# A change to a kernel

A Trainium2 kernel in Tile for eight cores. Each change is traced through the code before it is run; then its result is given, and at the end why.

## The inputs

From the reference program:

~~~python
kernel_name = 'mk_macaron_d2_jaxref_r8_5faf2a'
~~~

The reference program's inputs, by name, type and shape, before any split over the cores:

~~~text
L0_attn_x: bfloat16 [4, 512, 128]
L0_attn_W_DQ: bfloat16 [128, 32]
L0_attn_W_UQ: bfloat16 [32, 128]
L0_attn_W_QR: bfloat16 [32, 64]
L0_attn_W_DKV: bfloat16 [128, 32]
L0_attn_W_UK: bfloat16 [32, 128]
L0_attn_W_UV: bfloat16 [32, 128]
L0_attn_W_KR: bfloat16 [128, 4]
L0_attn_W_O: bfloat16 [128, 128]
L0_ffn_router_w: bfloat16 [128, 8]
L0_ffn_expert_bias: bfloat16 [8]
L0_ffn_w1: bfloat16 [8, 128, 128]
L0_ffn_w2: bfloat16 [8, 128, 128]
L0_ffn_w3: bfloat16 [8, 128, 128]
L0_ffn_sw1: bfloat16 [128, 128]
L0_ffn_sw2: bfloat16 [128, 128]
L0_ffn_sw3: bfloat16 [128, 128]
L1_attn_gate_W: bfloat16 [1152, 128]
L1_attn_value_W: bfloat16 [128, 128]
L1_attn_gamma: bfloat16 [128]
L1_attn_beta: bfloat16 [128]
L1_ffn_W_in: bfloat16 [2040, 128]
L1_ffn_b_in: bfloat16 [2040]
L1_ffn_W_out: bfloat16 [128, 2040]
~~~

## The kernel

This version passes the check below. Parts that the changes do not touch are left out, as marked.

~~~python
import numpy as np
import ml_dtypes
import concourse.bass as bass
from concourse import mybir
F32 = mybir.dt.float32
BF16 = mybir.dt.bfloat16
I32 = mybir.dt.int32
ALU = mybir.AluOpType
ACTF = mybir.ActivationFunctionType
AX = mybir.AxisListType
GROUPS = [list(range(8))]
SHIFTS = (0, -32, -16, -4, -1, 1, 4, 16, 32)
BIG = float(2 ** 20)
SCALE = float(1.0 / np.sqrt(np.float32(12.0)))
HALO = 32
LIM = 76.0 ** 2
def input_shard_spec():
    return {"L0_attn_x": (("core_a", "core_b"), None, None)}
def _tables():
    inv = 10000.0 ** (-np.arange(0, 4, 2, dtype=np.float64) / 4)
    pos = np.arange(512, dtype=np.float64)
    ang = pos[:, None] * inv
# ... lines 23 to 34 left out
    for order in ((3, 0, 2, 1), (2, 1, 0, 0)):
        q = np.concatenate([blk(tq, k) for k in order[:2]], 1)
        k_ = np.concatenate([blk(tk, k) for k in order], 1)
        rope.append(np.tile(np.concatenate([q, k_], 1), (4, 1)))
# ... lines 39 to 43 left out
    def anc(n):
        out = []
        while n > 0:
            p = (n - 1) // 2
            out.append((p, (n - 1) % 2))
            n = p
        return out
# ... lines 51 to 64 left out
    sel = np.stack([np.tile([1.0, 0.0], (128, 1)), np.tile([0.0, 1.0], (128, 1))])
# ... lines 66 to 69 left out
        masks.append(np.concatenate([np.concatenate(r, 1) for r in lay], 1))
# ... lines 71 to 78 left out
def kernel(tc, ins, outs):
# ... lines 80 to 88 left out
    pid = nc.partition_id()
    hid = pid % 2
    V, A, G, PE = nc.vector, nc.scalar, nc.gpsimd, nc.tensor
    def nosync(later, earlier):
        tc.add_manual_dep(
            later.ins, earlier.ins.name,
            mybir.DependencyInfo(mybir.DependencyClass.NoSync, mybir.DependencyReason.DATA),
            reason="psum group order",
        )
# ... lines 98 to 102 left out
    ):
        def wt(shape, dt, name):
            return wp.tile(shape, dt, name=name)
        def bank(shape, dt, name):
            return bp.tile(shape, dt, name=name, tag="bk")
        def st(shape, dt, name, bufs=4):
            return sp.tile(shape, dt, name=name, tag=name.split("@")[0], bufs=bufs)
# ... lines 110 to 120 left out
        ident = const[:, 0:128]
# ... lines 122 to 132 left out
        def wload(t, n, e0):
            nc.sync.dma_start(out=t[:, e0:e0 + 4, :], in_=ins["L0_ffn_w" + n][e0:e0 + 4, :, :].rearrange("e d h -> d e h"))
# ... lines 135 to 180 left out
        gw = wt([128, 9, 128], BF16, "gw")
        vw = wt([128, 128], BF16, "vw")
        gam = wt([128, 128], BF16, "gam")
        bet = wt([128, 128], BF16, "bet")
        def late_loads():
            V.memset(gw[:, 0, 0:1], 0.0)
            g_ = nc.sync.dma_start(out=gw[:], in_=ins["L1_attn_gate_W"][:, :].rearrange("(n e) d -> e n d", n=9))
            for t, src in ((vw, ins["L1_attn_value_W"][:, :]), (gam, ins["L1_attn_gamma"][:].partition_broadcast(128)),
                           (bet, ins["L1_attn_beta"][:].partition_broadcast(128))):
                nosync(nc.sync.dma_start(out=t[:], in_=src), g_)
        rwh = wt([128, 8], BF16, "rwh")
        A.mul(rwh[:], rw[:], 0.5)
        hF = [wt([128, 128], BF16, "hF%d" % i) for i in range(4)]
# ... lines 194 to 204 left out
        def warm(n, after=None):
            ps = bank([128, 512], F32, "warm%d" % n_warm[0])
            n_warm[0] += 1
            for _ in range(n):
                m = PE.matmul(ps[:], lhsT=wz[:, 0:128], rhs=wz[:], start=True, stop=True)
                if after is not None:
                    nosync(m, after)
        warm(8)
        last = {}
        def ln_stats(x, name, s6=None):
            mv = st([128, 2], F32, "mv@" + name)
            rs = st([128, 1], F32, "rs@" + name)
            if s6 is None:
                s6 = st([128, 6], F32, "s6@" + name)
                V.bn_stats(s6[:], x)
            V.bn_aggr(mv[:], s6[:])
            V.tensor_scalar(rs[:], mv[:, 1:2], 1e-5, None, op0=ALU.add)
            last["pow"] = G.tensor_tensor(rs[:], rs[:], neghalf[:], op=ALU.pow)
            return mv, rs
        def dum(n, cols=256):
            ps = bank([128, 512], F32, "dum%d" % n_warm[0])
            n_warm[0] += 1
            for _ in range(n):
                PE.matmul(ps[:, 0:cols], lhsT=wz[:, 0:128], rhs=wz[:, 0:cols], start=True, stop=True)
        def ln_x(x, mv, name):
            xm = st([128, 128], BF16, "xm@" + name)
            V.tensor_scalar(xm[:], x, mv[:, 0:1], None, op0=ALU.subtract)
            return xm
        def ln_h(x, name, stats=None, xm=None):
            mv, rs = stats or ln_stats(x, name)
            xm = xm or ln_x(x, mv, name)
            dg = st([128, 128], BF16, "dg@" + name)
            V.tensor_scalar(dg[:], ident, rs[:], None, op0=ALU.mult)
            return xm, dg
        def ln_t(xd, name, dst=None, rows=128, dve=False):
            ps = bank([128, 128], F32, "hTp@" + name)
            PE.matmul(ps[0:rows, :], lhsT=xd[0][:, 0:rows], rhs=xd[1][:], start=True, stop=True)
            if dst is None:
                dst = st([128, 128], BF16, "hT@" + name)[:]
            last[name] = (V.tensor_copy if dve else A.copy)(dst[0:rows], ps[0:rows, :])
            return dst
        def ln_T(x, name, dst=None, prio=0, rows=128):
            with tc.high_priority(offset=prio):
                return ln_t(ln_h(x, name), name, dst, rows)
# ... lines 249 to 276 left out
        PEM = {mybir.EngineType.PE}
        PVM = {mybir.EngineType.PE, mybir.EngineType.DVE}
        PVA = {mybir.EngineType.PE, mybir.EngineType.DVE, mybir.EngineType.Activation}
        def acc(t, name):
            return ap.tile([128, 512], F32, name=name, tag="acc%d" % t)
        def keep(a, n, cols=256):
            for _ in range(n):
                PE.matmul(a[:, 512 - cols:512], lhsT=wz[:, 0:128], rhs=wz[:, 0:cols], start=False, stop=False, skip_group_check=True)
        def moe_pair(xs, hT2, name, xos, ln, order, k, kg, kl):
# ... lines 286 to 303 left out
            gg, sab = {}, {}
            def AB(t, e0, mid=None):
                nm = "%s%d%d" % (name, t, e0)
                aps = bank([128, 4, 128], F32, nm + "a")
# ... lines 308 to 317 left out
            def GG(t, e0):
                sa, bps = sab[t, e0]
                g = st([128, 4, 128], BF16, "gg4@%s%d%d" % (name, t, e0), 4)
                V.tensor_tensor(g[:], sa[:], bps[:], op=ALU.mult)
                gg[t, e0] = g
            def E8():
                ab = bank([128, 2, 256], F32, name + "ab8")
                PE.matmul(ab[:, 0, :], lhsT=w1[:, 8, :], rhs=hT2[:, :], start=True, stop=True)
                PE.matmul(ab[:, 1, :], lhsT=w3[:, 8, :], rhs=hT2[:, :], start=True, stop=True)
                sa = st([128, 256], BF16, "sa8@" + name, 2)
                A.activation(sa[:], ab[:, 0, :], ACTF.Silu)
                g = st([128, 256], BF16, "gg8@" + name, 2)
                V.tensor_tensor(g[:], sa[:], ab[:, 1, :], op=ALU.mult)
                return g
            def RW(t, e0, E=V):
                nm = "%s%d%d" % (name, t, e0)
                rp = bank([128, 4, 128], F32, nm + "r")
                for j in range(4):
                    PE.matmul(rp[:, j, :], lhsT=wgs[t][:, e0 + j:e0 + j + 1].to_broadcast([128, 128]), rhs=ident, start=True, stop=True)
                R = st([128, 4, 128], BF16, "R@" + nm, 4)
                A.copy(R[:], rp[:])
                g = gg[t, e0]
                return E.tensor_tensor(g[:], g[:], R[:], op=ALU.mult)
            def Y(t, e0):
                for j in range(4):
                    last["y"] = PE.matmul(y[t][:, 0:128], lhsT=gg[t, e0][:, j, :], rhs=w2[:, e0 + j, :], start=False, stop=(e0 == 4 and j == 3), skip_group_check=True)
# ... lines 344 to 362 left out
            Y(0, 4)
            V.scalar_tensor_tensor(xos[0], y[0][:, 0:128], 0.5, xs[0], op0=ALU.mult, op1=ALU.add)
            Y(1, 0)
            Y(1, 4)
            V.scalar_tensor_tensor(xos[1], y[1][:, 0:128], 0.5, xs[1], op0=ALU.mult, op1=ALU.add)
        def flat(a):
            return a.rearrange("p a d -> p (a d)")
        x0 = [flat(xall[:, bass.ds(3 - hid, 1), :]), flat(xall[:, bass.ds(hid, 1), :])]
        x1 = [wt([128, 128], F32, "x1_%d" % t) for t in range(2)]
        hT1 = wt([128, 256], BF16, "hT1")
        with tc.manual_schedule(engines=PVA):
            moe_pair(x0, hT1, "m1", [x1[t][:] for t in range(2)], "ln1", ((1, 0), (0, 4)), lambda: dum(3, 512), lambda: dum(1, 512), 0)
        nosync(G.tensor_copy(wuqp[:, :, 0:8], wuq[:].rearrange("p (h d) -> p h d", h=16)), last["rw"])
        qr_v = wqr[:].rearrange("p (h i e) -> p h i e", h=16, i=2)
        wq_v = wuqp[:, :, 8:24].rearrange("p h (i a e r) -> p h i a e r", i=2, a=2, e=2)
        for i in range(2):
            for r in range(2):
                nosync(G.tensor_copy(wq_v[:, :, i, :, :, r], qr_v[:, :, i, :].unsqueeze(2).to_broadcast([32, 16, 2, 2])), last["rw"])
        kr16 = wt([128, 2, 4, 2], BF16, "kr16")
        nosync(G.tensor_copy(kr16[:], wkr[:].rearrange("p (i e) -> p i e", i=2).unsqueeze(2).to_broadcast([128, 2, 4, 2])), last["rw"])
        G.tensor_copy(wk[:, :, 8:24], kr16[:].rearrange("p i m e -> p (i m e)").unsqueeze(1).to_broadcast([128, 16, 16]))
        nosync(G.memset(brow[0:8, 127:128], 1.0), last["rw"])
        wdT_ps = bank([32, 2, 128], BF16, "wdT_ps")
        PE.transpose(wdT_ps[:, 0, :], wdq[:], ident)
        PE.transpose(wdT_ps[:, 1, :], wdkv[:], ident)
        wdT = wt([32, 2, 128], BF16, "wdT")
        V.tensor_copy(wdT[:], wdT_ps[:])
# ... lines 390 to 393 left out
        wq = wt([128, 512], BF16, "wq")
        A.copy(wq[:], wq_ps[:])
        A.copy(wk[:, :, 0:8], wk_ps[:].rearrange("p (h c) -> p h c", h=16))
        wv_ps = bank([128, 128], F32, "wv_ps")
        PE.matmul(wv_ps[:], lhsT=wdT[:, 1, :], rhs=wuv[:], start=True, stop=True)
        wv = wt([128, 128], BF16, "wv")
        A.copy(wv[:], wv_ps[:])
        wk_f = wk[:].rearrange("p h c -> p (h c)")
        hT = wt([128, 256], BF16, "hTa")
        winT = wt([128, 2, 8, 128], BF16, "winT")
        woutT = wt([128, 2, 8, 128], BF16, "woutT")
        win2 = wt([128, 2, 8, 128], BF16, "win2")
        def wtr(kind, c, q, act=False, after=None):
            ps = bank([128, 4, 128], BF16, "wtr%s%d%d" % (kind, c, q))
            for p in range(4):
                o = 255 * (4 * q + p) + 127 * c
                m = PE.transpose(ps[:, p, :], win2[:, c, 4 * q + p, :] if kind == "i" else wout[:, o:o + 128], ident)
                if after is not None:
                    nosync(m, after)
            last["wtr"] = (A.copy if act else V.tensor_copy)((winT if kind == "i" else woutT)[:, c, 4 * q:4 * q + 4], ps[:])
        def w2sub(c):
            for q in range(4):
                G.tensor_tensor(win2[:, c, 2 * q:2 * q + 2, 0:127], win[:, c, 2 * q:2 * q + 2, 0:127],
                                win[:, c, 2 * q:2 * q + 2, 127:128].to_broadcast([128, 2, 127]), op=ALU.subtract)
        QT = wt([128, 4, 256], BF16, "QT")
        QD = wt([128, 4, 128], BF16, "QD")
        KT = wt([128, 4, 256], BF16, "KT")
        KP = wt([128, 4, 256], BF16, "KP")
        hP = wt([128, 256], BF16, "hP")
        def proj(dst, col, w, src, tab, name):
            ps = bank([128, 4, 128], F32, name)
            for g in range(4):
                PE.matmul(ps[:, g, :], lhsT=w[:, 128 * g:128 * g + 128], rhs=src, start=True, stop=True)
            return V.tensor_tensor(dst[:, :, col:col + 128], ps[:], tab.unsqueeze(1).to_broadcast([128, 4, 128]), op=ALU.mult)
        def vproj(src, kb0, name):
            ps = bank([128, 2, 128], F32, name)
            for j in range(2):
                PE.matmul(ps[:, j, :], lhsT=src[:, 128 * j:128 * j + 128], rhs=wv[:], start=True, stop=True)
            V.tensor_copy(vext[:, kb0:kb0 + 2, :, 0:8], ps[:].rearrange("p j (h d) -> p j h d", h=16))
        o0t = acc(0, "oacc0")
        o0 = o0t[:, 0:144].rearrange("p (h c) -> p h c", h=16)
        o1 = ap.tile([128, 2, 16, 9], F32, name="oacc1", tag="acc1")
        def S(K, kc, Q, qc, half, name):
            pss = [bank([128, 4, 128], F32, name + "%d" % (2 * half + i)) for i in range(2)]
            for g in range(4):
                for i in range(2):
                    r = 2 * half + i
                    PE.matmul(pss[i][:, g, :],
                              lhsT=K[32 * r:32 * r + 32, g, kc:kc + 128],
# ... lines 443 to 445 left out
            for i in range(2):
                pt = st([128, 4, 128], BF16, "pt@" + name + "%d" % (2 * half + i), 10)
                e_ = A.activation(pt[:], pss[i][:], ACTF.Exp, scale=SCALE)
                if "exp" not in last:
                    nosync(e_, pl)
                last["exp"] = e_
                pts.append(pt)
            return pts
        def PV(pts, half, o, kb):
            for i in range(2):
                for g in range(4):
                    h = 4 * g + 2 * half + i
                    PE.matmul(o[:, h, :], lhsT=pts[i][:, g, :], rhs=vext[:, kb, h, :], start=False, stop=False, skip_group_check=True)
        x1m = wt([128, 2, 128], F32, "x1m")
        sq = wt([128, 4, 768], BF16, "sq")
# ... lines 461 to 463 left out
        cnt = wt([1, 1], I32, "cnt")
        with tc.manual_schedule(engines={mybir.EngineType.PE, mybir.EngineType.DVE, mybir.EngineType.Pool}):
            def kp(t):
                proj(KT, 128 * t, wk_f, hT[:, 128 * t:128 * t + 128], rope[:, 256 + 128 * t:384 + 128 * t], "kp%d" % t)
            def qp(t):
                proj(QT, 128 * t, wq, hT[:, 128 * t:128 * t + 128], rope[:, 128 * t:128 * t + 128], "qp%d" % t)
            st0 = ln_stats(x1[0][:], "ln20")
            st1 = ln_stats(x1[1][:], "ln21")
            xd0 = ln_x(x1[0][:], st0[0], "ln20")
            xd1 = ln_x(x1[1][:], st1[0], "ln21")
            PE.matmul(o0t[:, 0:144], lhsT=zrow[:, 0:128], rhs=zrow[:, 0:144], start=True, stop=False, skip_group_check=True)
            PE.matmul(o1[:].rearrange("p a h c -> p (a h c)"), lhsT=zrow[:, 0:128], rhs=zrow[:], start=True, stop=False, skip_group_check=True)
            keep(o0t, 6)
            xd0 = ln_h(x1[0][:], "ln20", st0, xd0)
            ln_t(xd0, "ln20", hT[:, 0:128])
            xd1 = ln_h(x1[1][:], "ln21", st1, xd1)
            keep(o0t, 1)
            ln_t(xd1, "ln21", hT[:, 128:256])
            kp(0)
            qp(0)
            evs = [wt([128, 8, 128], BF16, "every%d" % t) for t in range(2)]
            with tc.collective(replica_groups=GROUPS, shared_outs=[e[:] for e in evs], sems=2) as cc:
                incs = [cc.remote_dma_broadcast_einops(evs[t][:], hT[:, 128 * t:128 * t + 128], remote_sem=cc.sems[t], repeat="R p f -> S p R f")
                        for t in range(2)]
                for t in range(2):
                    cc.wait_inc(cc.sems[t], incs[t], acquire=[evs[t][:]])
            pl = A.preload_act_table_set("exp_and_others")
            nosync(pl, last["ln21"])
            sh = (pid // 2) * 2 + 1 - hid
            ev = [e[:, bass.ds(sh, 1), :].rearrange("p a f -> p (a f)") for e in evs]
            es = wt([128, 2, 128], BF16, "es")
            kp(1)
            late_loads()
            keep(o0t, 3)
            def mask(E, pts):
                for pt in pts:
                    E.tensor_tensor(pt[:], pt[:], tri.unsqueeze(1).to_broadcast([128, 4, 128]), op=ALU.mult)
            def sqr(E, n, X, c):
                E.tensor_tensor(sq[:, :, n:n + 128], X[:, :, c:c + 128], X[:, :, c:c + 128], op=ALU.mult)
            ll0 = S(KT, 0, QT, 0, 0, "aLL")
            ll1 = S(KT, 0, QT, 0, 1, "aLL")
            qp(1)
            sqr(G, 256, KT, 0)
            G.tensor_copy(QD[:], QT[:, :, bass.ds(hid * 128, 128)])
            sqr(G, 384, KT, 128)
            sqr(G, 128, QT, 128)
            for t in range(2):
                for u_ in range(2):
                    slot = hid if t == u_ else 1 - hid
                    r_ = slice(64 * u_, 64 * u_ + 64)
                    G.tensor_copy(flat(x1m[:][r_, bass.ds(slot, 1), :]), x1[t][r_, :])
            ls0 = S(KT, 128, QT, 0, 0, "aLs")
            sqr(V, 0, QT, 0)
            vproj(hT, 0, "vp")
            for t in range(2):
                V.tensor_copy(es[:, t, :], ev[t])
            V.tensor_copy(hP[:, 0:128], flat(es[:, bass.ds(hid, 1), :]))
            V.tensor_copy(hP[:, 128:256], es[:, 1, :])
            mask(V, ll0)
# ... lines 523 to 532 left out
            PV(ls0, 0, o0, 1)
            V.tensor_tensor(sq[:, :, 512:768], KP[:], KP[:], op=ALU.mult)
            d0 = S(KP, 0, QD, 0, 0, "aD")
            PV(ll1, 1, o0, 0)
# ... lines 537 to 553 left out
            for k in range(2):
                PE.transpose(nT[:, k, :], nm[:, k, :], ident)
            V.tensor_reduce(hm[:], nT[:], axis=AX.X, op=ALU.max)
            V.tensor_tensor(hm[:, 0:1], hm[:, 0:1], hm[:, 1:2], op=ALU.mult)
            V.tensor_scalar(okf[:], hm[:, 0:1], LIM, None, op0=ALU.is_le)
            PV(d1, 1, o1[:, 1], 2)
# ... lines 560 to 565 left out
            for t in (1, 0):
                V.tensor_scalar(osb[t][:], o1[:, 1], sel[:, t:t + 1], None, op0=ALU.mult)
            on = wt([128, 2, 128], BF16, "on")
            tot = [st([128, 16, 9], F32, "tot@%d" % t, 2) for t in range(2)]
            rc = [st([128, 16, 1], F32, "rc@%d" % t) for t in range(2)]
            def fin(t, k):
                ot = o0 if t == 0 else o1[:, 0]
                if k == 0:
                    V.tensor_tensor(tot[t][:], osb[t][:], ot, op=ALU.add)
                elif k == 1:
                    V.reciprocal(rc[t][:], tot[t][:, :, 8:9])
                else:
                    V.tensor_tensor(on[:, t, :].rearrange("p (h d) -> p h d", h=16), tot[t][:, :, 0:8],
                                    rc[t][:].to_broadcast([128, 16, 8]), op=ALU.mult)
            fin(1, 0)
            fin(1, 1)
            PV(lp0, 0, o0, 3)
            bps_ = bank([128, 16], BF16, "bT_ps")
            PE.transpose(bps_[:], brow[:], ident[0:16, 0:16])
            A.copy(win2[:, :, :, 127], bps_[:].rearrange("p (c k) -> p c k", c=2))
            wtr("o", 0, 0, True)
            PV(lp1, 1, o0, 3)
# ... lines 588 to 591 left out
        flag = nc.values_load(cnt[0:1, 0:1], min_val=0, max_val=16)
        with tc.If(flag < 16, preferred_fallthrough_block=False):
            am = wt([128, 2, 512], BF16, "am")
            nc.sync.dma_start(out=am[:], in_=amask_d[:, :, :].rearrange("h p c -> (h p) c")[bass.ds(hid * 128, 128), :].rearrange("p (t c) -> p t c", t=2))
            QTf = QT[:].rearrange("p g c -> p (g c)")
            KTf = KT[:].rearrange("p g c -> p (g c)")
            KPf = KP[:].rearrange("p g c -> p (g c)")
            vf = vext[:].rearrange("p k h c -> p k (h c)")
            with tc.For_i(0, 4, 1) as gi:
                Qc = st([128, 256], BF16, "fQ@", 1)
                Kc = st([128, 512], BF16, "fK@", 1)
                vc = st([128, 4, 36], BF16, "fV@", 1)
                oc = st([128, 2, 32], BF16, "fO@", 1)
                V.tensor_copy(Qc[:], QTf[:, bass.ds(gi * 256, 256)])
                V.tensor_copy(Kc[:, 0:256], KTf[:, bass.ds(gi * 256, 256)])
                V.tensor_copy(Kc[:, 256:512], KPf[:, bass.ds(gi * 256, 256)])
                V.tensor_copy(vc[:], vf[:, :, bass.ds(gi * 36, 36)])
                for t in range(2):
                    for r in range(4):
                        nmn = "%d_%d" % (t, r)
                        ps = bank([128, 512], F32, "fs" + nmn)
                        PE.matmul(ps[:], lhsT=Qc[32 * r:32 * r + 32, 128 * t:128 * t + 128], rhs=Kc[32 * r:32 * r + 32, :], start=True, stop=True)
                        scr = st([128, 512], F32, "fsc@" + nmn, 2)
                        V.tensor_scalar(scr[:], ps[:], -80.0, 80.0, op0=ALU.max, op1=ALU.min)
                        V.tensor_tensor(scr[:], scr[:], am[:, t, :], op=ALU.add)
                        fm = st([128, 2], F32, "fm@" + nmn, 2)
                        V.tensor_reduce(fm[:, 0:1], scr[:], axis=AX.X, op=ALU.max)
                        V.tensor_scalar(fm[:, 0:1], fm[:, 0:1], -SCALE, None, op0=ALU.mult)
                        fp = st([128, 512], BF16, "fp@" + nmn, 2)
                        A.activation(fp[:], scr[:], ACTF.Exp, bias=fm[:, 0:1], scale=SCALE, accum_out=fm[:, 1:2])
                        V.reciprocal(fm[:, 1:2], fm[:, 1:2])
                        tp = bank([128, 4, 128], BF16, "ft" + nmn)
                        for k in range(4):
                            PE.transpose(tp[:, k, :], fp[:, 128 * k:128 * k + 128], ident)
                        fpT = st([128, 4, 128], BF16, "fpT@" + nmn, 2)
                        V.tensor_copy(fpT[:], tp[:])
                        fo = bank([128, 8], F32, "fo" + nmn)
                        for k in range(4):
                            PE.matmul(fo[:], lhsT=fpT[:, k, :], rhs=vc[:, k, 9 * r:9 * r + 8], start=(k == 0), stop=(k == 3))
                        V.tensor_scalar(oc[:, t, 8 * r:8 * r + 8], fo[:], fm[:, 1:2], None, op0=ALU.mult)
                V.tensor_copy(on[:, :, bass.ds(gi * 32, 32)], oc[:])
        x2 = wt([128, 2, 128], F32, "x2")
        gwT = wt([128, 9, 128], BF16, "gwT")
        vwT = wt([128, 128], BF16, "vwT")
        with tc.manual_schedule(engines={mybir.EngineType.PE, mybir.EngineType.Activation}):
            oT_ps = bank([128, 2, 128], F32, "oT_ps")
            oT = wt([128, 256], BF16, "oT")
            pr = bank([128, 2, 128], F32, "pr")
            for t in (1, 0):
                tp_ = PE.matmul(oT_ps[:].rearrange("p s c -> p (s c)"), lhsT=on[:, t, :], rhs=perm[:, t, :], start=(t == 1), stop=(t == 0))
                if t == 1:
                    nosync(A.preload_act_table_set("silu_and_others"), tp_)
            wtr("i", 0, 0, True)
            for t in range(2):
                V.tensor_copy(oT[:, 128 * t:128 * t + 128], oT_ps[:, t, :])
            dum(1, 128)
            for t in range(2):
                PE.matmul(pr[:, t, :], lhsT=oT[:, 128 * t:128 * t + 128], rhs=wo[:], start=True, stop=True)
            for t in range(2):
                V.tensor_tensor(x2[:, t, :], pr[:, t, :], x1m[:, t, :], op=ALU.add)
            wtr("i", 0, 1, True)
            wtr("i", 1, 0, True)
            dum(2, 512)
            x3 = [wt([128, 128], F32, "x3_%d" % t) for t in range(2)]
            hT3 = wt([128, 256], BF16, "hT3")
        def m2_gate():
            dum(3, 512)
        def m2_fill():
            wtr("i", 1, 1, True)
            wtr("o", 1, 0, True)
            wtr("o", 0, 1, True)
            wtr("o", 1, 1, True)
        with tc.manual_schedule(engines=PVA):
            moe_pair([x2[:, t, :] for t in range(2)], hT3, "m2", [x3[t][:] for t in range(2)], "ln3", ((0, 4), (1, 0)), m2_fill, m2_gate, 1)
        def fff_pair(xs, name, hs, outs_, k0, stats=None):
            y = [acc(t, "%s_y%d" % (name, t)) for t in range(2)]
            hts, lg, act = {}, {}, {}
            def L(t, q, c):
                p = bank([128, 4, 128], F32, "%s%d%d%d" % (name, t, q, c))
                first = None
                for j in range(4):
                    m = PE.matmul(p[:, j, :], lhsT=winT[:, c, 4 * q + j, :], rhs=hts[t], start=(j == 0), stop=False, skip_group_check=True)
                    if first is None:
                        first = m
                    else:
                        nosync(m, first)
                lg[t, q, c] = p
            def D(t, q):
                dec = st([128, 4, 128], BF16, "dec@%s%d%d" % (name, t, q), 4)
                V.tensor_scalar(dec[:], lg[t, q, 0][:], 0.0, None, op0=ALU.is_gt)
                act[t, q] = st([128, 2, 4, 128], BF16, "act@%s%d%d" % (name, t, q), 4)
                return dec
            def P(t, q, c, dec):
                PE.matmul(lg[t, q, c][:], lhsT=(pathA, pathB)[c], rhs=dec[:], start=False, stop=True, skip_group_check=True)
                A.activation(act[t, q][:, c], lg[t, q, c][:], ACTF.Silu)
            def Y(t, q, c):
                for j in range(4):
                    PE.matmul(y[t][:, 0:128], lhsT=act[t, q][:, c, j, :], rhs=woutT[:, c, 4 * q + j, :],
                              start=(q == 0 and j == 0 and c == 0), stop=(q == 1 and j == 3 and c == 1), skip_group_check=True)
            def res(t):
                with tc.high_priority(offset=60):
                    V.scalar_tensor_tensor(outs_[t], y[t][:, 0:128], 0.5, xs[t], op0=ALU.mult, op1=ALU.add)
            dum(k0, 512)
            if stats is None:
                s0 = ln_stats(xs[0], name + "n0")
                xm0 = ln_x(xs[0], s0[0], name + "n0")
                s1 = ln_stats(xs[1], name + "n1")
                xd0 = ln_h(xs[0], name + "n0", s0, xm0)
                xd = [xd0, ln_h(xs[1], name + "n1", s1)]
            else:
                xd = stats
            with tc.high_priority(offset=60):
                hts[0] = ln_t(xd[0], name + "n0", hs[0][:], 127)
            dum(1, 256)
            L(0, 0, 0)
            L(0, 1, 0)
            d00 = D(0, 0)
            if callable(xd[1]):
                xd = (xd[0], xd[1]())
            d01 = D(0, 1)
            L(0, 0, 1)
            L(0, 1, 1)
            with tc.high_priority(offset=60):
                hts[1] = ln_t(xd[1], name + "n1", hs[1][:], 127)
            P(0, 0, 0, d00)
            P(0, 0, 1, d00)
            L(1, 0, 0)
            d10 = D(1, 0)
            P(0, 1, 0, d01)
            P(0, 1, 1, d01)
            L(1, 1, 0)
            d11 = D(1, 1)
            L(1, 0, 1)
            P(1, 0, 0, d10)
            P(1, 0, 1, d10)
            Y(0, 0, 0)
            Y(0, 0, 1)
            L(1, 1, 1)
            P(1, 1, 0, d11)
            P(1, 1, 1, d11)
            Y(0, 1, 0)
            Y(0, 1, 1)
            res(0)
            Y(1, 0, 0)
            Y(1, 0, 1)
            Y(1, 1, 0)
            Y(1, 1, 1)
            res(1)
        x4 = [wt([128, 128], F32, "x4_%d" % t) for t in range(2)]
        with tc.manual_schedule(engines=PVM):
            ylast = last["y"]
            for k, n in ((4, 4), (0, 4)):
                ps = bank([128, 4, 128], BF16, "gwTp%d" % k)
                for i in range(n):
                    nosync(PE.transpose(ps[:, i, :], gw[:, k + i, :], ident), ylast)
                A.copy(gwT[:, k:k + n], ps[:])
            ps = bank([128, 2, 128], BF16, "gvTp")
            PE.transpose(ps[:, 0, :], gw[:, 8, :], ident)
            PE.transpose(ps[:, 1, :], vw[:], ident)
            A.copy(gwT[:, 8, :], ps[:, 0, :])
            A.copy(vwT[:], ps[:, 1, :])
            fff_pair([x3[t][:] for t in range(2)], "f1", hF[0:2], [x4[t][:] for t in range(2)], 4)
        vx = wt([128, 256 + 2 * HALO], BF16, "vx")
        edge = wt([128, 2 * HALO], BF16, "edge")
        edges = wt([128, 8, 2 * HALO], BF16, "edges")
        ORDER = (1, 2, 3, 4, 5, 6, 7, 8)
        ths = []
        xb4 = []
        x5 = [wt([128, 128], F32, "x5_%d" % t) for t in range(2)]
        o = [acc(t, "go%d" % t) for t in range(2)]
        pgs = [wt([128, 9, 128], BF16, "pg%d" % t) for t in range(2)]
        base = [HALO, HALO + 128]
        hop = [192, -64]
        def vtok(t, s_):
            v0 = vx[:, base[t] + s_:base[t] + s_ + 64]
            return bass.AP(tensor=v0.tensor, offset=v0.offset, ap=[list(v0.ap[0]), [hop[t], 2], [1, 64]])
        def vsum(t, cs=None, first=True):
            if first:
                PE.matmul(o[t][:, 0:128], lhsT=wz[:, 0:128], rhs=wz[:, 0:128], start=True, stop=False, skip_group_check=True)
            for c, n in cs or [(c, n) for c in range(2) for n in range(9)]:
                if True:
                    c0 = base[t] + SHIFTS[n] + c * hop[t]
                    PE.matmul(o[t][64 * c:64 * c + 64, 0:128], lhsT=vx[:, c0:c0 + 64], rhs=halfI, start=False, stop=False, skip_group_check=True)
        def prod(t, n0):
            v0 = vx[:, base[t] + SHIFTS[n0]:base[t] + SHIFTS[n0] + 64]
            v2 = bass.AP(tensor=v0.tensor, offset=v0.offset, ap=[list(v0.ap[0]), [SHIFTS[n0 + 1] - SHIFTS[n0], 2], [hop[t], 2], [1, 64]])
            sl = slice(n0 - 1, n0 + 1)
            V.tensor_tensor(pgs[t][:, sl, :].rearrange("p s (c k) -> p s c k", c=2),
                            ths[t][:, sl, :].rearrange("p s (c k) -> p s c k", c=2), v2, op=ALU.mult)
        def half(n0, c):
            s0, ds_ = SHIFTS[n0], SHIFTS[n0 + 1] - SHIFTS[n0]
            v0 = vx[:, base[0] + s0 + c * hop[0]:base[0] + s0 + c * hop[0] + 64]
            v2 = bass.AP(tensor=v0.tensor, offset=v0.offset, ap=[list(v0.ap[0]), [ds_, 2], [1, 64]])
            V.tensor_tensor(pgs[0][:, n0 - 1:n0 + 1, 64 * c:64 * c + 64], ths[0][:, n0 - 1:n0 + 1, 64 * c:64 * c + 64], v2, op=ALU.mult)
        def psum(t, slots, last_=False):
            for i in slots:
                PE.matmul(o[t][:, 0:128], lhsT=pgs[t][:, i, :], rhs=halfI, start=False, stop=(last_ and i == slots[-1]), skip_group_check=True)
        def two(a):
            return a.rearrange("p (c k) -> p c k", c=2)
        hts = []
        def vproj5(t, hT):
            vps = bank([128, 128], F32, "vps%d" % t)
            PE.matmul(vps[:], lhsT=vwT[:], rhs=hT, start=True, stop=True)
            return vps
        def gates(t):
            hT = hts[t]
            th = wt([128, 9, 128], BF16, "gth%d" % t)
            ths.append(th)
            for q in range(2):
                gp = bank([128, 4, 128], F32, "gp%d%d" % (t, q))
                for j in range(4):
                    PE.matmul(gp[:, j, :], lhsT=gwT[:, ORDER[4 * q + j], :], rhs=hT, start=True, stop=True)
                A.activation(th[:, 4 * q:4 * q + 4, :], gp[:], ACTF.Tanh, scale=0.5)
            gp = bank([128, 128], F32, "gp%d2" % t)
            PE.matmul(gp[:], lhsT=gwT[:, 0, :], rhs=hT, start=True, stop=True)
            A.activation(th[:, 8, :], gp[:], ACTF.Tanh, scale=0.5)
            xb = wt([128, 128], F32, "xb4_%d" % t)
            G.tensor_tensor(xb[:], x4[t][:], bet[:], op=ALU.add)
            xb4.append(xb)
        def mid(t):
            V.tensor_tensor(two(pgs[t][:, 8, :]), two(ths[t][:, 8, :]), vtok(t, 0), op=ALU.mult)
        with tc.manual_schedule(engines=PVM):
            dum(1, 512)
            st0 = ln_stats(x4[0][:], "ln50")
            xm0 = ln_x(x4[0][:], st0[0], "ln50")
            s61 = st([128, 6], F32, "s6@ln51")
            V.bn_stats(s61[:], x4[1][:])
            xd0 = ln_h(x4[0][:], "ln50", st0, xm0)
            st1 = ln_stats(x4[1][:], "ln51", s61)
            xm1 = st([128, 128], BF16, "xm@ln51")
            V.tensor_scalar(xm1[:], x4[1][:], st1[0][:, 0:1], None, op0=ALU.subtract)
            hts.append(ln_t(xd0, "ln50"))
            vps = vproj5(0, hts[0])
            V.tensor_copy(edge[:, 0:HALO], vps[:, 0:HALO])
            V.tensor_copy(edge[:, HALO:2 * HALO], vps[:, 128 - HALO:128])
            V.tensor_copy(vtok(0, 0), two(vps[:]))
            with tc.collective(replica_groups=GROUPS, shared_outs=[edges[:]], sems=1) as cc:
                (recv,) = cc.sems
                inc = cc.remote_dma_broadcast_einops(edges[:], edge[:], remote_sem=recv, repeat="R p f -> S p R f")
                cc.wait_inc(recv, inc, acquire=[edges[:]])
            gates(0)
            dg1 = st([128, 128], BF16, "dg@ln51")
            V.tensor_scalar(dg1[:], ident, st1[1][:], None, op0=ALU.mult)
            dum(1, 256)
            hts.append(ln_t((xm1, dg1), "ln51", dve=True))
            dum(2, 128)
            vps = vproj5(1, hts[1])
            V.tensor_copy(vtok(1, 0), two(vps[:]))
            gates(1)
            mid(0)
            vsum(1)
            for n in (1, 3, 5, 7):
                prod(1, n)
            mid(1)
            psum(1, tuple(range(9)), True)
            ex_ = edges[:, bass.ds((pid // 2) * 2 + 1 - hid, 1), :].rearrange("p a f -> p (a f)")
            V.tensor_copy(vx[:, 0:HALO], ex_[:, HALO:2 * HALO])
            V.tensor_copy(vx[:, HALO + 256:2 * HALO + 256], ex_[:, 0:HALO])
            for n in (5, 7):
                half(n, 0)
            for n in (1, 3):
                half(n, 1)
            vsum(0)
            def sx(x, nm_):
                s6 = st([128, 6], F32, "s6@" + nm_)
                V.bn_stats(s6[:], x)
                return s6
            def ag(s6, nm_):
                mv = st([128, 2], F32, "mv@" + nm_)
                V.bn_aggr(mv[:], s6[:])
                return mv
            def rsq(mv, nm_):
                rs = st([128, 1], F32, "rs@" + nm_)
                V.tensor_scalar(rs[:], mv[:, 1:2], 1e-5, None, op0=ALU.add)
                G.tensor_tensor(rs[:], rs[:], neghalf[:], op=ALU.pow)
                return rs
            us = [st([128, 128], F32, "u@%d" % t, 2) for t in range(2)]
            def mku(t, mv):
                V.scalar_tensor_tensor(us[t][:], o[t][:, 0:128], mv[:, 0:1], gam[:], op0=ALU.subtract, op1=ALU.mult)
            def mkx(t, rs):
                V.scalar_tensor_tensor(x5[t][:], us[t][:], rs[:], xb4[t][:], op0=ALU.mult, op1=ALU.add)
            def mkm(t, mv):
                xm = st([128, 128], BF16, "xm@f2n%d" % t)
                V.tensor_scalar(xm[:], x5[t][:], mv[:, 0:1], None, op0=ALU.subtract)
                return xm
            def mkd(t, rs):
                dg = st([128, 128], BF16, "dg@f2n%d" % t)
                V.tensor_scalar(dg[:], ident, rs[:], None, op0=ALU.mult)
                return dg
            a1 = sx(o[1][:, 0:128], "lng1")
            half(1, 0)
            m1_ = ag(a1, "lng1")
            half(3, 0)
            r1 = rsq(m1_, "lng1")
            for n in (5, 7):
                half(n, 1)
            psum(0, (8, 0, 1, 2, 3, 4, 5, 6, 7), True)
            dum(8, 512)
            mku(1, m1_)
            a0 = sx(o[0][:, 0:128], "lng0")
            mkx(1, r1)
            m0 = ag(a0, "lng0")
            r0 = rsq(m0, "lng0")
            a1 = sx(x5[1][:], "f2n1")
            f1_ = ag(a1, "f2n1")
            r1 = rsq(f1_, "f2n1")
            mku(0, m0)
            xm1 = mkm(1, f1_)
            mkx(0, r0)
            dg1 = mkd(1, r1)
            a0 = sx(x5[0][:], "f2n0")
            f0 = ag(a0, "f2n0")
            r0 = rsq(f0, "f2n0")
            xm0 = mkm(0, f0)
        ress = [wt([128, 128], BF16, "res%d" % t) for t in range(2)]
        with tc.manual_schedule(engines=PVM):
            fff_pair([x5[t][:] for t in (1, 0)], "f2", hF[2:4], [ress[t][:] for t in (1, 0)], 0, ((xm1, dg1), lambda: (xm0, mkd(0, r0))))
        blk = ((3, -2), (0, 2))
        allr = [wt([64, 8, 2, 128], BF16, "allr%d" % t) for t in range(2)]
        with tc.collective(replica_groups=GROUPS, shared_outs=[a[:] for a in allr], sems=2) as cc:
            incs = {t: cc.remote_dma_broadcast_einops(allr[t][:], ress[t][:], remote_sem=cc.sems[t], repeat="R (q e) f -> S q R e f", sizes={"e": 2})
                    for t in (1, 0)}
            for t in (1, 0):
                cc.wait_inc(cc.sems[t], incs[t], acquire=[allr[t][:]])
        for t in (1, 0):
            for u_ in range(2):
                b0, bs = blk[u_ if t == 0 else 1 - u_]
                src = allr[t][32 * u_:32 * u_ + 32].rearrange("q (b h) e f -> q h b (e f)", h=2)
                o0_ = out[:, :, :]
                off = o0_.offset + (b0 * 128 + 64 * u_) * 128
                if bs > 0:
                    dst = bass.AP(tensor=o0_.tensor, offset=off, ap=[[256, 32], [bs * 16384, 8], [1, 256]])
                    nc.sync.dma_start(out=dst, in_=allr[t][32 * u_:32 * u_ + 32].rearrange("q r e f -> q r (e f)"))
                else:
                    for h in range(2):
                        dst = bass.AP(tensor=o0_.tensor, offset=off + h * bs * 16384, ap=[[256, 32], [65536, 4], [1, 256]])
                        (nc.scalar, nc.gpsimd)[h].dma_start(out=dst, in_=src[:, h])
~~~

## The check

Each version is built for the chip and then run in the instruction-level simulator with its race detector on. The run must end, and the outputs must be finite and agree with the reference within bounds. A version can fail by a data race, a semaphore race, a deadlock, NaN or inf, wrong values, a read of memory that it has not written, or a refusal by the build. The simulator fills memory that was never written with NaN and refuses most reads of bytes that still belong to an earlier tile. Tile gives a tile its slot at its first write; tiles of one tag take their slots in the order in which the code first writes them, while other ready work may be reordered; a deadlock over slots is found when the kernel is built.

## Change 1, to the kernel above

~~~diff
--- before.py
+++ after.py
@@ -663,7 +663,7 @@
             wtr("o", 1, 1, True)
         with tc.manual_schedule(engines=PVA):
             moe_pair([x2[:, t, :] for t in range(2)], hT3, "m2", [x3[t][:] for t in range(2)], "ln3", ((0, 4), (1, 0)), m2_fill, m2_gate, 1)
-        def fff_pair(xs, name, hs, outs_, k0, stats=None):
+        def fff_pair(xs, name, hs, outs_, k0, stats=None, hooks=None):
             y = [acc(t, "%s_y%d" % (name, t)) for t in range(2)]
             hts, lg, act = {}, {}, {}
             def L(t, q, c):
@@ -711,9 +711,12 @@
             d01 = D(0, 1)
             L(0, 0, 1)
             L(0, 1, 1)
+            if hooks is None:
+                P(0, 0, 0, d00)
             with tc.high_priority(offset=60):
                 hts[1] = ln_t(xd[1], name + "n1", hs[1][:], 127)
-            P(0, 0, 0, d00)
+            if hooks is not None:
+                P(0, 0, 0, d00)
             P(0, 0, 1, d00)
             L(1, 0, 0)
             d10 = D(1, 0)
@@ -721,36 +724,44 @@
             P(0, 1, 1, d01)
             L(1, 1, 0)
             d11 = D(1, 1)
-            L(1, 0, 1)
-            P(1, 0, 0, d10)
-            P(1, 0, 1, d10)
-            Y(0, 0, 0)
-            Y(0, 0, 1)
-            L(1, 1, 1)
-            P(1, 1, 0, d11)
-            P(1, 1, 1, d11)
-            Y(0, 1, 0)
-            Y(0, 1, 1)
-            res(0)
-            Y(1, 0, 0)
-            Y(1, 0, 1)
-            Y(1, 1, 0)
-            Y(1, 1, 1)
-            res(1)
+            if hooks is None:
+                L(1, 0, 1)
+                P(1, 0, 0, d10)
+                P(1, 0, 1, d10)
+                Y(0, 0, 0)
+                Y(0, 0, 1)
+                L(1, 1, 1)
+                P(1, 1, 0, d11)
+                P(1, 1, 1, d11)
+                Y(0, 1, 0)
+                Y(0, 1, 1)
+                res(0)
+                Y(1, 0, 0)
+                Y(1, 0, 1)
+                Y(1, 1, 0)
+                Y(1, 1, 1)
+                res(1)
+            else:
+                Y(0, 0, 0)
+                Y(0, 0, 1)
+                L(1, 0, 1)
+                Y(0, 1, 0)
+                Y(0, 1, 1)
+                res(0)
+                hooks[0]()
+                P(1, 0, 0, d10)
+                P(1, 0, 1, d10)
+                L(1, 1, 1)
+                P(1, 1, 0, d11)
+                P(1, 1, 1, d11)
+                Y(1, 0, 0)
+                Y(1, 0, 1)
+                hooks[1]()
+                Y(1, 1, 0)
+                Y(1, 1, 1)
+                hooks[2]()
+                res(1)
         x4 = [wt([128, 128], F32, "x4_%d" % t) for t in range(2)]
-        with tc.manual_schedule(engines=PVM):
-            ylast = last["y"]
-            for k, n in ((4, 4), (0, 4)):
-                ps = bank([128, 4, 128], BF16, "gwTp%d" % k)
-                for i in range(n):
-                    nosync(PE.transpose(ps[:, i, :], gw[:, k + i, :], ident), ylast)
-                A.copy(gwT[:, k:k + n], ps[:])
-            ps = bank([128, 2, 128], BF16, "gvTp")
-            PE.transpose(ps[:, 0, :], gw[:, 8, :], ident)
-            PE.transpose(ps[:, 1, :], vw[:], ident)
-            A.copy(gwT[:, 8, :], ps[:, 0, :])
-            A.copy(vwT[:], ps[:, 1, :])
-            fff_pair([x3[t][:] for t in range(2)], "f1", hF[0:2], [x4[t][:] for t in range(2)], 4)
         vx = wt([128, 256 + 2 * HALO], BF16, "vx")
         edge = wt([128, 2 * HALO], BF16, "edge")
         edges = wt([128, 8, 2 * HALO], BF16, "edges")
@@ -810,48 +821,67 @@
             xb4.append(xb)
         def mid(t):
             V.tensor_tensor(two(pgs[t][:, 8, :]), two(ths[t][:, 8, :]), vtok(t, 0), op=ALU.mult)
+        l5 = {}
+        def h0():
+            l5["st"] = ln_stats(x4[0][:], "ln50")
+            l5["xd"] = ln_h(x4[0][:], "ln50", l5["st"], ln_x(x4[0][:], l5["st"][0], "ln50"))
+        def h1():
+            hts.append(ln_t(l5["xd"], "ln50"))
+        def h2():
+            l5["vps"] = vproj5(0, hts[0])
+        INT = [(0, n) for n in (0, 5, 6, 7, 8)] + [(1, n) for n in (0, 1, 2, 3, 4)]
+        EDG = [(0, n) for n in (1, 2, 3, 4)] + [(1, n) for n in (5, 6, 7, 8)]
         with tc.manual_schedule(engines=PVM):
-            dum(1, 512)
-            st0 = ln_stats(x4[0][:], "ln50")
-            xm0 = ln_x(x4[0][:], st0[0], "ln50")
-            s61 = st([128, 6], F32, "s6@ln51")
-            V.bn_stats(s61[:], x4[1][:])
-            xd0 = ln_h(x4[0][:], "ln50", st0, xm0)
-            st1 = ln_stats(x4[1][:], "ln51", s61)
-            xm1 = st([128, 128], BF16, "xm@ln51")
-            V.tensor_scalar(xm1[:], x4[1][:], st1[0][:, 0:1], None, op0=ALU.subtract)
-            hts.append(ln_t(xd0, "ln50"))
-            vps = vproj5(0, hts[0])
+            ylast = last["y"]
+            for k, n in ((4, 4), (0, 4)):
+                ps = bank([128, 4, 128], BF16, "gwTp%d" % k)
+                for i in range(n):
+                    nosync(PE.transpose(ps[:, i, :], gw[:, k + i, :], ident), ylast)
+                A.copy(gwT[:, k:k + n], ps[:])
+            ps = bank([128, 2, 128], BF16, "gvTp")
+            PE.transpose(ps[:, 0, :], gw[:, 8, :], ident)
+            PE.transpose(ps[:, 1, :], vw[:], ident)
+            A.copy(gwT[:, 8, :], ps[:, 0, :])
+            A.copy(vwT[:], ps[:, 1, :])
+            fff_pair([x3[t][:] for t in range(2)], "f1", hF[0:2], [x4[t][:] for t in range(2)], 4, None, (h0, h1, h2))
+            vps = l5["vps"]
             V.tensor_copy(edge[:, 0:HALO], vps[:, 0:HALO])
             V.tensor_copy(edge[:, HALO:2 * HALO], vps[:, 128 - HALO:128])
-            V.tensor_copy(vtok(0, 0), two(vps[:]))
             with tc.collective(replica_groups=GROUPS, shared_outs=[edges[:]], sems=1) as cc:
                 (recv,) = cc.sems
                 inc = cc.remote_dma_broadcast_einops(edges[:], edge[:], remote_sem=recv, repeat="R p f -> S p R f")
                 cc.wait_inc(recv, inc, acquire=[edges[:]])
             gates(0)
-            dg1 = st([128, 128], BF16, "dg@ln51")
-            V.tensor_scalar(dg1[:], ident, st1[1][:], None, op0=ALU.mult)
+            s61 = st([128, 6], F32, "s6@ln51")
+            V.bn_stats(s61[:], x4[1][:])
+            V.tensor_copy(vtok(0, 0), two(vps[:]))
+            st1 = ln_stats(x4[1][:], "ln51", s61)
+            xm1 = ln_x(x4[1][:], st1[0], "ln51")
+            dum(3, 512)
+            xd1 = ln_h(x4[1][:], "ln51", st1, xm1)
+            hts.append(ln_t(xd1, "ln51"))
             dum(1, 256)
-            hts.append(ln_t((xm1, dg1), "ln51", dve=True))
-            dum(2, 128)
             vps = vproj5(1, hts[1])
+            mid(0)
             V.tensor_copy(vtok(1, 0), two(vps[:]))
             gates(1)
-            mid(0)
             vsum(1)
-            for n in (1, 3, 5, 7):
-                prod(1, n)
-            mid(1)
-            psum(1, tuple(range(9)), True)
-            ex_ = edges[:, bass.ds((pid // 2) * 2 + 1 - hid, 1), :].rearrange("p a f -> p (a f)")
-            V.tensor_copy(vx[:, 0:HALO], ex_[:, HALO:2 * HALO])
-            V.tensor_copy(vx[:, HALO + 256:2 * HALO + 256], ex_[:, 0:HALO])
             for n in (5, 7):
                 half(n, 0)
             for n in (1, 3):
                 half(n, 1)
-            vsum(0)
+            vsum(0, INT)
+            ex_ = edges[:, bass.ds((pid // 2) * 2 + 1 - hid, 1), :].rearrange("p a f -> p (a f)")
+            V.tensor_copy(vx[:, 0:HALO], ex_[:, HALO:2 * HALO])
+            V.tensor_copy(vx[:, HALO + 256:2 * HALO + 256], ex_[:, 0:HALO])
+            for n in (1, 3):
+                half(n, 0)
+            for n in (5, 7):
+                half(n, 1)
+            vsum(0, EDG, False)
+            psum(0, (8, 0, 1, 2, 3, 4, 5, 6, 7), True)
+            prod(1, 1)
+            prod(1, 3)
             def sx(x, nm_):
                 s6 = st([128, 6], F32, "s6@" + nm_)
                 V.bn_stats(s6[:], x)
@@ -878,42 +908,41 @@
                 dg = st([128, 128], BF16, "dg@f2n%d" % t)
                 V.tensor_scalar(dg[:], ident, rs[:], None, op0=ALU.mult)
                 return dg
+            a0 = sx(o[0][:, 0:128], "lng0")
+            prod(1, 5)
+            m0 = ag(a0, "lng0")
+            prod(1, 7)
+            r0 = rsq(m0, "lng0")
+            mid(1)
+            psum(1, tuple(range(9)), True)
+            dum(6, 512)
+            mku(0, m0)
             a1 = sx(o[1][:, 0:128], "lng1")
-            half(1, 0)
+            mkx(0, r0)
             m1_ = ag(a1, "lng1")
-            half(3, 0)
             r1 = rsq(m1_, "lng1")
-            for n in (5, 7):
-                half(n, 1)
-            psum(0, (8, 0, 1, 2, 3, 4, 5, 6, 7), True)
-            dum(8, 512)
+            a0 = sx(x5[0][:], "f2n0")
+            f0 = ag(a0, "f2n0")
+            r0 = rsq(f0, "f2n0")
             mku(1, m1_)
-            a0 = sx(o[0][:, 0:128], "lng0")
+            xm0 = mkm(0, f0)
             mkx(1, r1)
-            m0 = ag(a0, "lng0")
-            r0 = rsq(m0, "lng0")
+            dg0 = mkd(0, r0)
             a1 = sx(x5[1][:], "f2n1")
             f1_ = ag(a1, "f2n1")
             r1 = rsq(f1_, "f2n1")
-            mku(0, m0)
             xm1 = mkm(1, f1_)
-            mkx(0, r0)
-            dg1 = mkd(1, r1)
-            a0 = sx(x5[0][:], "f2n0")
-            f0 = ag(a0, "f2n0")
-            r0 = rsq(f0, "f2n0")
-            xm0 = mkm(0, f0)
         ress = [wt([128, 128], BF16, "res%d" % t) for t in range(2)]
         with tc.manual_schedule(engines=PVM):
-            fff_pair([x5[t][:] for t in (1, 0)], "f2", hF[2:4], [ress[t][:] for t in (1, 0)], 0, ((xm1, dg1), lambda: (xm0, mkd(0, r0))))
+            fff_pair([x5[t][:] for t in (0, 1)], "f2", hF[2:4], [ress[t][:] for t in (0, 1)], 0, ((xm0, dg0), lambda: (xm1, mkd(1, r1))))
         blk = ((3, -2), (0, 2))
         allr = [wt([64, 8, 2, 128], BF16, "allr%d" % t) for t in range(2)]
         with tc.collective(replica_groups=GROUPS, shared_outs=[a[:] for a in allr], sems=2) as cc:
             incs = {t: cc.remote_dma_broadcast_einops(allr[t][:], ress[t][:], remote_sem=cc.sems[t], repeat="R (q e) f -> S q R e f", sizes={"e": 2})
-                    for t in (1, 0)}
-            for t in (1, 0):
+                    for t in (0, 1)}
+            for t in (0, 1):
                 cc.wait_inc(cc.sems[t], incs[t], acquire=[allr[t][:]])
-        for t in (1, 0):
+        for t in (0, 1):
             for u_ in range(2):
                 b0, bs = blk[u_ if t == 0 else 1 - u_]
                 src = allr[t][32 * u_:32 * u_ + 32].rearrange("q (b h) e f -> q h b (e f)", h=2)
~~~

### Trace

1. Hunks in order.
- `fff_pair` gains `hooks=None`.
- `P(0, 0, 0, d00)` moves before the second `ln_t` when `hooks is None`. This touches bank tile `lg[0,0,0]`.
- The tail splits. The `None` branch keeps the old order. The other branch runs `Y(0,..)` and `res(0)` earlier and calls three hooks. It touches `y[t]` (tags acc0, acc1), the "bk" banks and `x4[0]`.
- The block with the `gw` transposes and the f1 call moves below the definitions, so `o = [acc(t, "go%d" % t) ...]` now comes before the f1 `y` tiles.
- New `h0`, `h1`, `h2`, `l5`, `INT` and `EDG`.
- Gate stage: `vtok(0, 0)`, the `ln51` chain and `mid(0)` move. Token tile 0 is summed in two parts, and tile 1's products come after it.
- The order of the norms is swapped between 0 and 1. The f2 call, the last collective and the output loops run `(0, 1)`.

2. Do the hook names resolve? `h1` does `hts.append(ln_t(l5["xd"], "ln50"))`. `fff_pair` has its own dict, `hts, lg, act = {}, {}, {}`, but `h1` is defined in `kernel`, so it sees the kernel's list `hts = []`, assigned before the call. `h2` then reads `hts[0]`, which is that one entry; `ln51` appends the second, and `gates(t)` indexes 0 and 1 correctly. The call passes `4, None, (h0, h1, h2)`, so `stats` is None and `hooks` is the tuple.

3. Do the go tiles steal acc slots from f1? `tile()` for `go0` now comes before `f1_y0`, both under tag acc0. A slot is given at first write. Tag acc0 is first written by f1's `Y(0,0,0)`, then by `vsum(0, INT)`, whose zero matmul comes after f1's `res(0)`, the last reader of `f1_y0`. Tag acc1 has `Y(1,0,0)`, `res(1)`, then `vsum(1)`. First writes stay f1 before go, so the earlier `tile()` call does not matter.

4. Accumulation flags in the hooked tail. `Y` starts at `q == 0 and j == 0 and c == 0` and stops at q=1, c=1, j=3. For t=0 the order is (0,0), (0,1), (1,0), (1,1) in (q,c), and t=1 has the same order. Each group has its own bank, so the Trainium skill's rule that a start matmul clears the written bits of its whole bank on the quadrants it writes harms no neighbour. `L(1,0,1)` between the Y calls writes a "bk" tile with its own start at j=0.

5. Is each `act` ready, and can PE and DVE wait on each other? PE order after d11: Y(0,0,0) needs P(0,0,0); Y(0,0,1) needs P(0,0,1); Y(0,1,*) need P(0,1,*). All four P calls are earlier on PE. DVE order: d00, d01, d10, d11, `res(0)`, then h0's stats, subtract and `dg`, then `res(1)`. d10 and d11 need L(1,0,0) and L(1,1,0), which precede the Y calls on PE. P(1,0,0) needs d10 only. h1's matmul needs h0's `xm` and `dg`, which need `res(0)` and the Pool `pow`, but nothing later on PE. h2's matmul needs the ACT copy of h1. `res(1)` needs Y(1,1,1), issued before h2. The dependencies run forward only.

6. Bank pressure. The "bk" buffer count is in a part left out. In the first half of f1 the live tiles are the four lg tiles of t=0 and one hTp, then L(1,0,0); this prefix is the old one. In the new tail, L(1,0,1) is written with lg[1,0,0] and lg[1,1,0] pending and the t=0 lg tiles draining on ACT, which waits for no later PE work. L(1,1,1) comes after both P(1,0,*), giving at most four pending. Then hTp and `vps0` follow as those drain. `vps0` is kept through `gates(0)` (three banks), but its last reader, `vtok(0, 0)`, sits on DVE behind only the edge copies and a `bn_stats` of `x4[1]`, with no PE work behind it. In f2 the early P releases lg[0,0,0] sooner, before hTp is needed. No release waits on a later first write.

7. Does P(0,0,0) in f2 read a written `dec`? `d00 = D(0, 0)` is traced before it and DVE runs it before `xd[1]()`. Closed.

8. Gate stage columns. vx is 320 wide, own columns 32..288. Tile 0 chunks start at 32 and 224 (`base` 32, `hop` 192); tile 1 chunks at 160 and 96. INT for c=0 takes shifts 0, 1, 4, 16, 32: the lowest read is column 32, the highest end 32+32+64=128. For c=1 it takes 0, -32, -16, -4, -1: from 192 to 288. All lie in 32..288, written by `vtok(0, 0)` and `vtok(1, 0)`, both traced earlier. The early `half(5,0)`, `half(7,0)`, `half(1,1)`, `half(3,1)` use the same shifts. EDG c=0 with -32 reads 0..64 and c=1 with +32 reads 256..320; both come after the two halo copies from `ex_`, which come after `cc.wait_inc`. No read meets an unwritten halo.

9. Is any shift lost or doubled? INT has 5+5 pairs and EDG 4+4, 18 in all, disjoint: c=0 has {0,5,6,7,8} and {1,2,3,4}; c=1 has {0..4} and {5..8}. The full loop is 2·9=18. `vsum(0, EDG, False)` skips the zeroing matmul, so the INT sums are kept, and the start was issued once over all 128 partitions and 128 columns.

10. Products. For `psum(0, ...)`, slots 0..7 of `pgs[0]`: n0=1,3,5,7 for both halves, four calls before and four after the halo. Slot 8 is `mid(0)`, traced after `vtok(0, 0)` and `gates(0)`. For tile 1, `prod` 1, 3, 5, 7 and `mid(1)` precede `psum(1, ...)` in trace. Their reads run 64..256. Complete.

11. Could PE and DVE wait in a circle here? DVE: `sx(o[0])` waits `psum(0)`, then prod(1,5), prod(1,7), `mid(1)`. PE: `psum(0)` then `psum(1)`. `psum(0)` needs only halves before `sx(o[0])`, so no circle. While DVE reads o[0], PE writes o[1] in another bank, hence no collision.

12. Rebound names. `mkx(0, r0)` takes the lng0 `r0` before `r0 = rsq(f0, ...)`; `dg0 = mkd(0, r0)` comes after it. `mkx(1, r1)` uses lng1's `r1`; the lambda reads the final `r1`, from `f1_`, and `xm1 = mkm(1, f1_)`, replacing the ln51 one. `mku(0, m0)` and `mku(1, m1_)` match their tiles. Tags mv, rs, xm, dg have four slots; the f2n pair follows lng0 and lng1, all with finished readers by then.

13. Output side. `x5[0]` gives `ress[0]`, `x5[1]` gives `ress[1]`. `incs` is keyed by t, with `cc.sems[t]` per t, so the reversed order keeps each wait with its own increment. `blk` selection depends on t and is unchanged, so the destinations stay the same.

14. Legality: `ln51` now evacuates by `A.copy`, and the Trainium skill lets ScalarE read PSUM. Pool gets no PSUM operand: `pow` works on SBUF `rs`.

15. Weighing: the riskiest new access is the interior sum of tile 0 before the halo arrives; the column ranges of step 8 and the 18 pairs of step 9 close it. Next is the acc-slot order, closed by first-write order in step 3. The unseen bank count leaves a small remainder. The forecast is a pass.

Verdict before the run: it passes the check (chance of passing: 89 in 100).

### Result

The version passed the check.

## Why change 1 passed

A near version read memory that it had not written, or went out of bounds:

~~~text
concourse.bass_interp.WorkerFailure: Worker process crashed during simulation: 1 (exit code 1), 2 (exit code 1), 3 (exit code 1), 4 (exit code 1), 5 (exit code 1), 6 (exit code 1), 7 (exit code 1), 8 (exit code 1)
Worker 1 raised RuntimeError: Attempt to read data for sbuf tensor vx_1343 (id: 218) accessed memory that's partially uninitialized
(The other workers' errors are in this exception's `raised`, and on stderr.)
~~~

From that version to this one:

~~~diff
--- before.py
+++ after.py
@@ -858,19 +858,18 @@
             st1 = ln_stats(x4[1][:], "ln51", s61)
             xm1 = ln_x(x4[1][:], st1[0], "ln51")
-            dum(1, 512)
-            vsum(0, INT)
-            dum(2, 512)
-            for n in (1, 3):
-                half(n, 1)
+            dum(3, 512)
             xd1 = ln_h(x4[1][:], "ln51", st1, xm1)
             hts.append(ln_t(xd1, "ln51"))
             dum(1, 256)
             vps = vproj5(1, hts[1])
-            for n in (5, 7):
-                half(n, 0)
             mid(0)
             V.tensor_copy(vtok(1, 0), two(vps[:]))
             gates(1)
             vsum(1)
+            for n in (5, 7):
+                half(n, 0)
+            for n in (1, 3):
+                half(n, 1)
+            vsum(0, INT)
             ex_ = edges[:, bass.ds((pid // 2) * 2 + 1 - hid, 1), :].rearrange("p a f -> p (a f)")
             V.tensor_copy(vx[:, 0:HALO], ex_[:, HALO:2 * HALO])
~~~

The easiest break was summing tile 0's interior before tile 1's values are in `vx`. With `base = [HALO, HALO + 128]` and `hop = [192, -64]`, tile 0 owns columns 32..96 and 224..288, and tile 1 owns 96..224. `INT` avoids the halo but not tile 1: chunk 0 with shift 32 reads 64..128, and chunk 1 with shift -32 reads 192..256.

Here `V.tensor_copy(vtok(1, 0), two(vps[:]))` is written before the four interior `half` calls and `vsum(0, INT)`, so those reads depend on that copy. The old kernel called `vsum(0)` after it too.

The near version put `vsum(0, INT)`, `half(1, 1)`, `half(3, 1)`, `half(5, 0)` and `half(7, 0)` before that copy, and its run stopped on `vx_1343`, "partially uninitialized". Partially fits: the own columns were written, tile 1's were not. The message does not name the reader; likely it is `vsum(0, INT)` or `half(1, 1)`, which reads tile 1's columns 192..224 through shifts -32 and -16. The deciding rule comes from the message and the stated check: no read of bytes that nothing has written. The halo reads stay behind `acquire=[edges[:]]`, which makes this core's later reads of `edges` wait for the count.

The trace in hindsight. Step 8 decided it: its ranges recount correctly and it rests on "`vtok(1, 0)`, both traced earlier", exactly what the near version lacked.

Step 6 is false in "behind only the edge copies and a `bn_stats`": `res(1)`, traced after `hooks[2]()`, also precedes `vtok(0, 0)` on DVE. Its input `Y(1,1,1)` precedes `h2` on PE, so no cycle follows. Step 11 is false in "`psum(0)` needs only halves": slot 8 also needs `mid(0)`, which is earlier on DVE, so its finding stands. Step 12 is false in "all with finished readers by then": `mku(1, m1_)` and `mkx(1, r1)` still read the lng1 tiles after the f2n0 `mv` and `rs` are written. With four slots per tag the f2n pair comes four tiles after ln50 and ln51 in those two tags, and the readers of those are done, so the finding stands.

The pass settles the doubt over the unprinted bank count, on which step 6 rested: a deadlock over slots is found when the kernel is built.

To carry over. When a shifted sum over a shared buffer is split into an interior and an edge part and moved earlier, compute the columns each shift reads and check that every tile owning them is written first, not just that the halo is avoided.
